# A change to a kernel

A Trainium2 kernel in raw Bass. Each change is traced through the code before it is run; then its result is given, and at the end why.

## The inputs

From the reference program:

~~~python
kernel_name = 'mk_gnn_preln_d2_gnn_r8_c8a63d'
~~~

The reference program's inputs, by name, type and shape:

~~~text
x: float32 [12500, 128]
src: int32 [400000]
dst: int32 [400000]
edge_type_8: int32 [400000]
edge_weight: float32 [400000]
L0_gnn_W1: float32 [257, 128]
L0_gnn_b1: float32 [128]
L0_gnn_W2: float32 [128, 128]
L0_gnn_b2: float32 [128]
L0_gnn_U1: float32 [256, 128]
L0_gnn_c1: float32 [128]
L0_gnn_U2: float32 [128, 128]
L0_gnn_c2: float32 [128]
L1_gnn_weight: float32 [4, 128, 128]
L1_gnn_w_comp: float32 [8, 4]
L1_gnn_root_weight: float32 [128, 128]
L1_gnn_bias: float32 [128]
~~~

## The kernel

This version passes the check below. Parts that the changes do not touch are left out, as marked.

~~~python
import concourse.bass as bass
from concourse import mybir
from contextlib import ExitStack
P = 128
GT = 4
GE = GT * P
GPI = 8
TPI = GT * GPI
PPI = GPI // 2
TURN = 2 * GPI
BATCH = 4
AHEAD = 12
HOT = 3
# ... lines 14 to 20 stand in the diff
OCT = 4
BEHIND = 11
def after(eng, sem, n):
    if not (isinstance(n, int) and n <= 0):
        eng.wait_ge(sem, n)
def there(k):
    return not (isinstance(k, int) and k < 0)
def gnn(nc, x, dst, first, last, src_cols, dst_cols, next_cols, type_cols, w, W1, b1, W2, b2, U1, c1, U2, c2,
        basis, comp_t, root, bias, out, n_real):
    fp32, bf16, i32 = mybir.dt.float32, mybir.dt.bfloat16, mybir.dt.int32
    ALU, ACT, AX = mybir.AluOpType, mybir.ActivationFunctionType, mybir.AxisListType
    NP, D = x.shape
    NT = NP // P
    ET = src_cols.shape[1]
    EP = ET * P
    ITERS = ET // TPI
    NGRP = ITERS * GPI
    NPAIR = NGRP // 2
    NB, _, _ = basis.shape
    NR = comp_t.shape[1]
    CH = 7
    NCH = NT // CH
    CW = CH * P
    CA = 4 * P
    MP = 112
    MG = NGRP // MP
    HALF = 2 * GE
    EPS = 1e-5
    LOW = 3.0e38
    FAR = 2.0 ** 20
    assert NT % (2 * CH) == 0 and 7 * MG * GE // 2 <= NP and NGRP % MP == 0 and D == P and ITERS >= 3 and NCH >= 8
    p_tab = nc.dram_tensor("p_tab", (NP, D), fp32).ap()
# ... lines 53 to 62 left out
    def sem(name):
        return ctx.enter_context(nc.semaphore(name))
    def tensors(stack, tag=""):
        def sb(name, shape, dt):
            return stack.enter_context(nc.sbuf_tensor(name + tag, shape, dt))
# ... lines 68 to 93 left out
    def marks_memory(work):
        n = MG * GE
# ... lines 96 to 98 left out
    def marks_sync(sp, m, base_b):
        dI, pI, cont, lowm, relb = m
        rows = dst[0:EP].rearrange("(p e) -> p e", p=MP)
        sp.dma_start(dI[0:MP, 1:MG * GE + 1], dst[1:EP + 1].rearrange("(p e) -> p e", p=MP)).then_inc(dst_loaded, 16)
        sp.dma_start(dI[0:MP, 0:1], rows[:, 0:1], allow_slow_non_contiguous=True).then_inc(prev_loaded, 16)
        sp.dma_start(base_b[:, :], first.partition_broadcast(P)).then_inc(base_loaded, 16)
    def marks_sync_store(sp, m, wide=False):
# ... lines 106 to 118 left out
    def marks_vector(dve, m, wide=False):
        dL = m[0][0:MP, :]
        cont, lowm, relb = (v[0:MP, :] for v in m[2:5])
        dI, pI = dL[:, 1:MG * GE + 1], dL[:, 0:MG * GE]
        g3 = lambda v: v.rearrange("p (g e) -> p g e", e=GE)
        base = g3(dI)[:, :, 0:1].to_broadcast([MP, MG, GE])
        dve.wait_ge(dst_loaded, 16)
        dve.wait_ge(prev_loaded, 16)
        nc.vector.tensor_tensor(cont, dI, pI, ALU.is_equal).then_inc(mark_step, 1)
# ... lines 128 to 132 left out
        if wide:
            dve.wait_ge(mark_step, 2)
            last = g3(dI)[:, :, GE - 1:GE].to_broadcast([MP, MG, GE])
# ... lines 136 to 141 left out
    def marks_vector_places(dve, m, base_b, relc):
# ... lines 143 to 149 left out
        nc.vector.scalar_tensor_tensor(out=g3(relc), in0=g3(dcol), scalar=shift[:, 0:1],
                                       in1=base_b[:, :].unsqueeze(2).to_broadcast([P, NGRP, GT]),
# ... lines 152 to 159 left out
    with ctx:
# ... lines 161 to 163 left out
        idx0 = keep("idx0", [P, ET], i32)
        win = keep("win", [1, NGRP], i32)
        lane = keep("lane", [P, W], fp32)
        pidx = keep("pidx", [P, 1], fp32)
# ... lines 168 to 187 left out
        with ExitStack() as ph:
# ... lines 189 to 221 left out
            with nc.Block() as block:
                @block.sync
                def _(sp):
# ... lines 225 to 232 left out
                    for k in range(NCH):
                        if k + FIRST < NCH:
                            load(k + FIRST)
                        if k + FIRST == NCH:
                            sp.dma_start(idx0[:, 0:TURN * GT], src_cols[:, 0:TURN * GT]).then_inc(idx_loaded, 16)
# ... lines 238 to 247 left out
                def _(pool):
# ... lines 249 to 252 left out
                    pool.iota(lane[:, :], pattern=[[1, W]], base=0, channel_multiplier=0,
                              allow_small_or_imprecise_dtypes=True)
                    pool.iota(pidx[:, :], pattern=[[0, 1]], base=0, channel_multiplier=1,
# ... lines 256 to 327 left out
                        dve.wait_ge(moments_done, k + 1)
                        nc.vector.scalar_tensor_tensor(out=nmr[:, k % 2, :], in0=mv[:, k % 2, :, 0], scalar=-1.0, in1=rstd[:, k % 2, :],
                                                       op0=ALU.mult, op1=ALU.mult).then_inc(scaled, 1)
                    def copy(k):
                        for j in (2 * k, 2 * k + 1):
                            dve.wait_ge(p_done, j + 1)
                            if j >= RING:
                                dve.wait_ge(p_stored[j % RING], 16 * (j // RING))
                            nc.vector.tensor_copy(pr[:, j % RING, :], psP[:, j % RING, 0:CW]).then_inc(p_copied, 1)
                    moments(0)
                    moments(1)
                    for k in range(NCH):
                        scale(k)
                        if k + 2 < NCH:
                            moments(k + 2)
                        if k >= 2:
                            copy(k - 2)
                    copy(NCH - 2)
                    copy(NCH - 1)
        consts_loaded = sem("consts_loaded")
        w1c_loaded = sem("w1c_loaded")
        agg_zeroed = sem("agg_zeroed")
        idx_ready = sem("idx_ready")
        gathered = [sem(f"gathered{n}") for n in range(GPI)]
        places_loaded = [sem(f"places_loaded{n}") for n in range(GPI // 2)]
        masks_loaded = [sem(f"masks_loaded{n}") for n in range(GPI // 2)]
        rows_loaded = [sem(f"rows_loaded{n}") for n in range(GPI // 2)]
        onehot_ready = sem("onehot_ready")
        z_done = sem("z_done")
        relu_done = sem("relu_done")
        msg_done = sem("msg_done")
# ... lines 359 to 375 stand in the diff
                def _(pool):
                    pool.dma_reset()
                    for s in sems:
                        pool.sem_clear(s)
        def max_edges(tag, again, wide=False):
            WQ = W + wide
            with ExitStack() as ph:
                sb, ps = tensors(ph, tag)
                G = sb("G", [P, GPI, GT, D], fp32)
                Qw = sb("Qw", [WQ + 1, GPI, D], fp32)
                oh = sb("oh", [WQ + 1, GPI, GE], fp32)
                Z = sb("Z", [P, 2, GE], fp32)
                R = sb("R", [P, 2, GE], fp32)
                O = sb("O", [P, 2, GE], fp32)
                E = sb("E", [P, 2, GT, W], fp32)
                pl = sb("pl", [WQ, GPI // 2, HALF], bf16)
                mk = sb("mk", [P, GPI // 2, HALF], bf16)
                idxs = sb("idxs", [P, TURN, GT], i32)
                assert NGRP % TURN == 0
# ... lines 395 to 407 stand in the diff
                    relc = sb("relc", [P, ET], bf16)
                    base_b = sb("base_b", [P, NGRP], i32)
                    ends = sb("ends", [1, NGRP], i32)
                    m = marks_memory(work[:, :])
                with nc.Block() as block:
                    @block.sync
                    def _(sp):
                        if opening:
                            marks_sync(sp, m, base_b)
                            sp.dma_start(ends[:, :], row(last)).then_inc(lasts_loaded, 16)
                            marks_sync_store(sp, m)
                            marks_sync_cols(sp, m)
                            sp.dma_start(idx0[:, TURN * GT:ET], src_cols[:, TURN * GT:ET]).then_inc(idx_loaded, 16)
                            sp.wait_ge(pad_zeroed, 1)
                            sp.dma_start(q_tab[NP:NP + W, :], zrow[:, :]).then_inc(pad_stored, 16)
                        for s in range(GPI):
                            sp.dma_start(Qw[WQ:WQ + 1, s, :], W1[2 * D:2 * D + 1, :]).then_inc(w1c_loaded, 16)
                        sp.dma_start(w2[:, :], W2).then_inc(consts_loaded, 16)
                        sp.dma_start(b1c[:, :], col(b1)).then_inc(consts_loaded, 16)
                        sp.dma_start(b2b[:, :], b2.partition_broadcast(P)).then_inc(consts_loaded, 16)
                        if wide:
                            sp.dma_start(tail[:, :], row(last)).then_inc(tail_loaded, 16)
                            sp.wait_ge(tail_loaded, 16)
                        if opening:
                            sp.wait_ge(pad_stored, 16)
                            sp.wait_ge(marks_stored, 32)
                        def step(i, s):
                            k, r = TURN * i + s, s % GPI
                            if there(k - GPI):
                                sp.wait_ge(z_done, k - GPI + 1 + (s % 2 == 0))
                            sp.nop(nofuse=True)
                            r0 = sp.value_load(win[0:1, bass.ds(k, 1)], min_val=0, max_val=NP)
                            sp.dma_start(Qw[0:W, r, :], q_tab[bass.ds(r0, W), :]).then_inc(rows_loaded[r // 2], 16)
                            if wide:
                                r1 = sp.value_load(tail[0:1, bass.ds(k, 1)], min_val=0, max_val=NP)
                                sp.dma_start(Qw[W:WQ, r, :], q_tab[bass.ds(r1, 1), :]).then_inc(rows_loaded[r // 2], 16)
                            if s % 2 == 0:
                                h = r // 2
                                sp.dma_start(oh[WQ:WQ + 1, r:r + 2, :].rearrange("p a e -> p (a e)"),
                                             row(w)[:, bass.ds(k * GE, HALF)]).then_inc(rows_loaded[h], 16)
                                if there(k - GPI):
                                    sp.wait_ge(scanned, k - GPI + 3)
                                    sp.nop(nofuse=True)
                                sp.dma_start(pl[:, h, :], marks[0, bass.ds(k * GE, HALF)].partition_broadcast(WQ)
                                             ).then_inc(places_loaded[h], 16)
                                sp.dma_start(mk[:, h, :], marks[1, bass.ds(k * GE, HALF)].partition_broadcast(P)
# ... lines 454 to 458 left out
                    def _(pool):
                        if opening:
                            pool.memset(zrow[:, :], 0.0).then_inc(pad_zeroed, 1)
                        def step(i, s):
                            k, r = TURN * i + s, s % GPI
                            if s % BATCH == 0:
                                pool.wait_ge(idx_ready, TURN // BATCH * i + s // BATCH + 1)
                                pool.nop(nofuse=True)
                            if there(k - GPI):
                                pool.wait_ge(z_done, k - GPI + 1)
                                pool.nop(nofuse=True)
                            for j in range(GT):
                                pool.indirect_dma_start(G[:, r, j, :], None, p_tab,
                                                        bass.IndirectOffsetOnAxis(ap=idxs[:, s, j:j + 1], axis=0)
                                                        ).then_inc(gathered[r], 16)
                        sweep(pool, step)
                    @block.tensor
                    def _(pe):
                        pe.wait_ge(consts_loaded, 48)
                        pe.wait_ge(w1c_loaded, 16 * GPI)
                        def z(i, s):
                            k, b, r = TURN * i + s, s % 2, s % GPI
                            n = TURN // GPI * i + s // GPI
                            pe.wait_ge(gathered[r], 16 * GT * (n + 1))
# ... lines 483 to 485 left out
                            pe.wait_ge(onehot_ready, k + 1)
                            if s % 2 == 0:
                                pe.wait_ge(rows_loaded[r // 2], 16 * (3 + 2 * wide) * (n + 1))
                            nc.tensor.matmul(psZ[:, b, :], Qw[:, r, :], oh[:, r, :], start=False, stop=True).then_inc(z_done, 1)
# ... lines 490 to 496 left out
                            ins.then_inc(back_done, 1)
                        def pick(k, b):
                            pe.wait_ge(picks_ready, k + 1)
                            for j in range(GT):
                                ins = nc.tensor.matmul(psE[:, b, 0:W], O[:, b, j * P:(j + 1) * P], E[:, b, j, :],
                                                       start=j == 0, stop=j == GT - 1)
                            ins.then_inc(picked, 1)
                        def step(i, s):
                            k = TURN * i + s
                            z(i, s)
                            if there(k - 1):
                                msg(k - 1, (s + 1) % 2)
                            if there(k - 2):
                                back(k - 2, s % 2)
                            if there(k - 3):
                                pick(k - 3, (s + 1) % 2)
                        sweep(pe, step)
                        msg(NGRP - 1, 1)
                        back(NGRP - 2, 0)
                        pick(NGRP - 3, 1)
                        back(NGRP - 1, 1)
                        pick(NGRP - 2, 0)
                        pick(NGRP - 1, 1)
                    @block.scalar
                    def _(act):
                        act.wait_ge(consts_loaded, 48)
                        def step(i, s):
                            k, b = TURN * i + s, s % 2
                            act.wait_ge(z_done, k + 1)
                            if there(k - 2):
                                act.wait_ge(msg_done, k - 1)
                            nc.scalar.activation(Z[:, b, :], psZ[:, b, :], ACT.Relu, bias=b1c[:, 0:1]).then_inc(relu_done, 1)
# ... lines 529 to 536 stand in the diff
                                for r in range(s % GPI, s % GPI + BATCH):
                                    dve.wait_ge(gathered[r], 16 * GT * (TURN // GPI * (i - 1) + s // GPI + 1))
                            nc.vector.tensor_copy(idxs[:, s:s + BATCH, :].rearrange("p s j -> p (s j)"),
                                                  idx0[:, bass.ds(k * GT, BATCH * GT)]).then_inc(idx_ready, 1)
                        def onehot(i, s):
                            k, b, r = TURN * i + s, s % 2, s % GPI
# ... lines 543 to 550 stand in the diff
                            dve.wait_ge(msg_done, k + 1)
                            dve.wait_ge(scanned, k + 1)
                            if there(k - 2):
                                dve.wait_ge(back_done, k - 1)
                            nc.vector.tensor_tensor_scan(R[:, b, :], mk[:, r // 2, b * GE:(b + 1) * GE], psM[:, b, :],
                                                         R[:, 1 - b, GE - 1:GE], ALU.add, ALU.max).then_inc(scanned, 1)
                        def picks(k, b):
                            dve.wait_ge(back_done, k + 1)
                            if there(k - 2):
                                dve.wait_ge(picked, k - 1)
# ... lines 561 to 567 stand in the diff
                            dve.wait_ge(picked, k + 1)
                            after(dve, added, k)
                            dve.nop(nofuse=True)
                            r0 = dve.value_load(win[0:1, bass.ds(k, 1)], min_val=0, max_val=NP)
                            to = aggT[:, bass.ds(r0, W)]
                            nc.vector.tensor_tensor(to, psE[:, b, 0:W], to, ALU.add).then_inc(added, 1)
                        for s in range(0, AHEAD, BATCH):
                            indices(0, s)
                        if opening:
                            marks_vector(dve, m)
                            dve.wait_ge(lasts_loaded, 16)
                            nc.vector.tensor_tensor(ends[:, :], ends[:, :], win[:, :], ALU.subtract).then_inc(pass_step, 1)
                            dve.wait_ge(pass_step, 1)
                            nc.vector.tensor_reduce(npass[0:1, 0:1], ends[:, :], AX.X, ALU.max).then_inc(pass_step, 1)
                            dve.wait_ge(pass_step, 2)
                            nc.vector.tensor_scalar(npass[0:1, 0:1], npass[0:1, 0:1], LOGW, None, ALU.logical_shift_right).then_inc(pass_step, 1)
# ... lines 584 to 590 stand in the diff
                            marks_vector_places(dve, m, base_b, relc[:, :])
                            marks_vector_lasts(dve, m, relc[:, :], relL)
                            dve.wait_ge(marks_stored, 32)
                            dve.wait_ge(idx_loaded, 32)
                        dve.wait_ge(consts_loaded, 48)
                        if not again:
                            nc.vector.memset(aggT[:, 0:NP + W], 0.0).then_inc(agg_zeroed, 1)
                            dve.wait_ge(agg_zeroed, 1)
                        def step(i, s):
                            k = TURN * i + s
                            if not (isinstance(k, int) and k + HOT >= NGRP):
                                onehot(i + (s + HOT) // TURN, (s + HOT) % TURN)
                            if s % BATCH == 0 and not (isinstance(k, int) and k + AHEAD >= NGRP):
                                indices(i + (s + AHEAD) // TURN, (s + AHEAD) % TURN)
                            if there(k - 1):
                                scan(i - (s == 0), (s + TURN - 1) % TURN)
                            if there(k - 2):
                                picks(k - 2, s % 2)
                            if there(k - 3):
                                add(k - 3, (s + 1) % 2)
                        sweep(dve, step)
                        scan(NGRP // TURN - 1, TURN - 1)
                        picks(NGRP - 2, 0)
                        add(NGRP - 3, 1)
                        picks(NGRP - 1, 1)
                        add(NGRP - 2, 0)
                        add(NGRP - 1, 1)
        win_moved = sem("win_moved")
        def move_windows(tag, relL=None, wide=False):
            with ExitStack() as ph:
                sb, _ = tensors(ph, tag)
# ... lines 622 to 624 left out
                else:
                    spare = sb("spare", [P, 7 * MG * GE // 2], fp32)
# ... lines 627 to 644 left out
        def enter():
            for eng in (nc.sync, nc.gpsimd, nc.tensor, nc.scalar, nc.vector):
                eng.nop(nofuse=True)
# ... lines 648 to 651 left out
        with nc.If(more > 1):
            enter()
            clear(mark_sems + edge_sems)
            move_windows("_w", relL, True)
            max_edges("_w", False, True)
            with nc.Fori(1, more):
                clear(mark_sems + edge_sems)
# ... lines 659 to 664 left out
        with ExitStack() as ph:
# ... lines 666 to 701 left out
            with nc.Block() as block:
# ... lines 703 to 713 left out
                def _(pool):
                    pool.wait_ge(wts_loaded, 16 * len(loads))
                    for k in range(NCH):
                        pool.wait_ge(x_again[k], 16)
                        nc.gpsimd.tensor_tensor(rows(k), rows(k), c2b[:, :].unsqueeze(1).to_broadcast([P, CH, D]), ALU.add).then_inc(x_offset, 1)
# ... lines 719 to 769 left out
                        nc.vector.tensor_tensor(rows(k), psX[:, k % 2, 0:CW].rearrange("p (t d) -> p t d", t=CH), rows(k), ALU.add).then_inc(x1_added, 1)
                    def moments(k):
                        dve.wait_ge(x1_added, k + 1)
                        for t in range(CH):
                            ins = nc.vector.bn_stats(stat2[:, k % 2, t, :], xa[:, k * CH + t, :])
                        ins.then_inc(stats2_done, 1)
                        dve.wait_ge(stats2_done, k + 1)
                        for t in range(CH):
                            ins = nc.vector.bn_aggr(mv2[:, k % 2, t, :], stat2[:, k % 2, t, :])
                        ins.then_inc(moments2_done, 1)
                    def scale(k):
                        dve.wait_ge(std2_done, k + 1)
                        if k >= 2:
                            dve.wait_ge(normed2, k - 1)
                        nc.vector.reciprocal(rs2[:, k % 2, :], std2[:, k % 2, :]).then_inc(rs2_done, 1)
                        dve.wait_ge(rs2_done, k + 1)
                        dve.wait_ge(moments2_done, k + 1)
                        nc.vector.scalar_tensor_tensor(out=nmr2[:, k % 2, :], in0=mv2[:, k % 2, :, 0], scalar=-1.0, in1=rs2[:, k % 2, :],
                                                       op0=ALU.mult, op1=ALU.mult).then_inc(scaled2, 1)
                    for k in range(NCH + 2):
                        if 0 <= k - 2 < NCH:
                            scale(k - 2)
                        if 0 <= k - 1 < NCH:
                            take(k - 1)
                            moments(k - 1)
        l1_consts = sem("l1_consts")
        l1_iota = sem("l1_iota")
        consts_kept = sem("consts_kept")
        root_loaded = sem("root_loaded")
        h2_turned = sem("h2_turned")
        h2_kept = sem("h2_kept")
# ... lines 801 to 807 stand in the diff
        hot_ready = sem("hot_ready")
        sel_ready = sem("sel_ready")
# ... lines 810 to 816 stand in the diff
                sb, ps = tensors(ph, tag)
                L1I = NGRP // GPL
                GN, SN = GPL * GT * D, 2 * 2 * GT * NB * W
                NOCT = NPAIR // OCT
                assert NGRP % GPL == 0 and L1I >= 3 and GN + SN <= NT * P
                G = hT[:, 0:GN].rearrange("p (s j d) -> p s j d", s=GPL, j=GT)
                S = [hT[:, GN:GN + SN].rearrange("p (c t b w) -> p c t b w", c=2, t=2 * GT, b=NB),
                     sb("S", [P, 2, 2 * GT, NB, W], fp32)]
                def rounds(eng, step, lead=1):
                    for i in range(lead):
                        for q in range(PPL):
                            step(i, q)
                    with eng.Fori(lead, L1I - 1) as i:
                        for q in range(PPL):
                            step(i, q)
                    for q in range(PPL):
                        step(L1I - 1, q)
                typ = sb("typ", [P, 2, TPI], i32)
                relc = sb("relc1", [P, 2, TPI], bf16)
                V = sb("V", [P, NB, D], fp32)
                compb = sb("compb", [P, NB, NR], fp32)
                rel_no = sb("rel_no", [P, NR], fp32)
                thot = sb("thot", [P, TPI, NR], fp32)
                tprod = sb("tprod", [P, TPI, NB, NR], fp32)
                hot = sb("hot", [P, 2, 2 * GT, W], fp32)
                A = sb("A", [P, 2, NB, OCT, 2 * W], fp32)
                idxs = sb("idxs1", [P, GPL, GT], i32)
                psA = ps("psA1", [P, BANKS, 2 * NB * W])
                psV = ps("psV1", [P, 2, OCT * 2 * W])
                psK = ps("psK1", [P, GE])
                psC = ps("psC1", [P, GE])
                assert W + NR + NB * NR <= GE and TPI * NB <= GE
                laneP = psK[:, 0:W]
                rel_noP = psK[:, W:W + NR]
                compP = psK[:, W + NR:W + NR + NB * NR].rearrange("p (b r) -> p b r", b=NB)
                coef = psC[:, 0:TPI * NB].rearrange("p (t b) -> p t b", b=NB)
                rooted = tag == ""
                if rooted:
                    rootw = sb("rootw", [P, D], fp32)
                    biasc = sb("biasc", [P, 1], fp32)
                    h2T = [A[:, c, :, :, :].rearrange("p b o w -> p (b o w)")[:, 0:CW] for c in range(2)]
                    psH = [psA[:, 2 * c:2 * c + 2, :].rearrange("p b n -> p (b n)") for c in range(2)]
                    psR = psV[:, :, :].rearrange("p c n -> p (c n)")
                with nc.Block() as block:
                    @block.sync
                    def _(sp):
                        if rooted:
                            sp.dma_start(rootw[:, :], root).then_inc(root_loaded, 16)
                            sp.dma_start(biasc[:, :], col(bias)).then_inc(root_loaded, 16)
# ... lines 866 to 872 stand in the diff
                                    sp.wait_ge(hot_ready, OCT * (n - 2) + OCT)
                                    sp.nop(nofuse=True)
                                sp.dma_start(typ[:, c, :], type_cols[:, bass.ds(n * TPI, TPI)]).then_inc(kinds_loaded[c], 16)
                                sp.dma_start(relc[:, c, :], relc_tab[:, bass.ds(n * TPI, TPI)]).then_inc(kinds_loaded[c], 16)
                        rounds(sp, step)
                    @block.gpsimd
                    def _(pool):
                        pool.iota(rel_no[:, :], pattern=[[1, NR]], base=0, channel_multiplier=0,
                                  allow_small_or_imprecise_dtypes=True).then_inc(l1_iota, 1)
# ... lines 882 to 888 stand in the diff
                                pool.nop(nofuse=True)
                            for s in range(2 * q, 2 * q + 2):
                                for j in range(GT):
                                    pool.indirect_dma_start(G[:, s, j, :], None, h2_tab,
                                                            bass.IndirectOffsetOnAxis(ap=idxs[:, s, j:j + 1], axis=0)
                                                            ).then_inc(l1_gathered[q], 16)
                        rounds(pool, step)
                    @block.tensor
                    def _(pe):
                        if rooted:
                            pe.wait_ge(root_loaded, 32)
                            def turn(k):
                                after(pe, h2_kept, k - 1)
                                for t in range(CH):
                                    a = k * CW + t * P
                                    ins = nc.tensor.transpose(psH[k % 2][:, t * P:(t + 1) * P], aggT[:, a:a + P], ident[:, :])
                                ins.then_inc(h2_turned, 1)
                            def root_term(k):
                                pe.wait_ge(h2_kept, k + 1)
                                after(pe, root_kept, k)
                                for a, n in ((0, CA), (CA, CW - CA)):
                                    ins = nc.tensor.matmul(psR[:, a:a + n], rootw[:, :], h2T[k % 2][:, a:a + n], start=True, stop=True)
                                ins.then_inc(root_done, 1)
                            turn(0)
                            for k in range(NCH):
                                if k + 1 < NCH:
                                    turn(k + 1)
                                root_term(k)
                            pe.wait_ge(root_kept, NCH)
                        pe.wait_ge(l1_consts, 16 * (NB + 1))
                        def sums(i, q):
                            p, b = PPL * i + q, q % BANKS
                            if there(p - BANKS):
                                pe.wait_ge(sums_copied, p - BANKS + 1)
                            pe.wait_ge(sel_ready, p + 1)
                            pe.wait_ge(l1_gathered[q], 16 * 2 * GT * (i + 1))
# ... lines 925 to 935 left out
                        def step(i, q):
                            p = PPL * i + q
                            ins = sums(i, q)
                            if q % OCT == OCT - 1 and there(p - 2 * OCT + 1):
                                ins = bases((q // OCT + 1) % 2)
                            ins.then_inc(pair_done, 1)
                        rounds(pe, step)
                        pe.wait_ge(sums_copied, NPAIR)
                        pe.wait_ge(l1_added, 2 * OCT * (NOCT - 2))
                        bases((NOCT - 1) % 2).then_inc(pair_done, 1)
                    @block.scalar
                    def _(act):
                        if rooted:
                            act.wait_ge(root_loaded, 32)
                            def keep(k):
                                act.wait_ge(h2_turned, k + 1)
                                after(act, root_done, k - 1)
                                nc.scalar.activation(h2T[k % 2], psH[k % 2][:, 0:CW], ACT.Copy).then_inc(h2_kept, 1)
                            def keep_root(k):
                                act.wait_ge(root_done, k + 1)
                                nc.scalar.activation(aggT[:, k * CW:(k + 1) * CW], psR[:, 0:CW], ACT.Identity,
                                                     bias=biasc[:, 0:1]).then_inc(root_kept, 1)
                            keep(0)
                            for k in range(NCH):
                                if k + 1 < NCH:
                                    keep(k + 1)
                                keep_root(k)
                        def step(i, q):
                            p = PPL * i + q
                            act.wait_ge(pair_done, p + 1)
                            nc.scalar.activation(A[:, q // OCT, :, q % OCT, :].rearrange("p b (u w) -> p b u w", u=2),
                                                 psA[:, q % BANKS, :].rearrange("p (u b w) -> p b u w", u=2, b=NB),
                                                 ACT.Copy).then_inc(sums_copied, 1)
                        rounds(act, step)
                    @block.vector
                    def _(dve):
                        dve.wait_ge(l1_consts, 16 * (NB + 1))
                        dve.wait_ge(l1_iota, 1)
                        nc.vector.tensor_copy(laneP, lane[:, :]).then_inc(consts_kept, 1)
# ... lines 975 to 988 stand in the diff
                            nc.vector.tensor_tensor(thot[:, :, :], typ[:, c, :].unsqueeze(2).to_broadcast([P, TPI, NR]),
                                                    rel_noP.unsqueeze(1).to_broadcast([P, TPI, NR]),
                                                    ALU.is_equal).then_inc(types_hot, 1)
                            dve.wait_ge(types_hot, n + 1)
                            for b in range(NB):
                                ins = nc.vector.tensor_tensor(tprod[:, :, b, :], thot[:, :, :],
                                                              compP[:, b, :].unsqueeze(1).to_broadcast([P, TPI, NR]), ALU.mult)
                            ins.then_inc(coef_step, 1)
                            dve.wait_ge(coef_step, 2 * n + 1)
                            nc.vector.tensor_reduce(coef[:, :, :], tprod[:, :, :, :], AX.X, ALU.add).then_inc(coef_step, 1)
                        def select(i, q):
                            p = PPL * i + q
                            c, t = q // PPI, q % PPI * 2 * GT
                            if there(p - 2):
                                dve.wait_ge(sel_ready, p - 1)
                            nc.vector.tensor_tensor(hot[:, q % 2, :, :], laneP.unsqueeze(1).to_broadcast([P, 2 * GT, W]),
                                                    relc[:, c, t:t + 2 * GT].unsqueeze(2).to_broadcast([P, 2 * GT, W]),
                                                    ALU.is_equal).then_inc(hot_ready, 1)
                            dve.wait_ge(hot_ready, p + 1)
                            dve.wait_ge(coef_step, 2 * (2 * i + c) + 2)
                            if there(p - 4):
                                dve.wait_ge(pair_done, p - 3)
                            for u in range(2):
                                a = u * GT
                                ins = nc.vector.tensor_tensor(S[q // 2 % 2][:, q % 2, a:a + GT, :, :],
                                                              hot[:, q % 2, a:a + GT, :].unsqueeze(2).to_broadcast([P, GT, NB, W]),
                                                              coef[:, t + a:t + a + GT, :].unsqueeze(3).to_broadcast([P, GT, NB, W]),
                                                              ALU.mult)
                            ins.then_inc(sel_ready, 1)
                        def add(k, o, g):
                            if rooted and isinstance(k, int) and k == 0:
                                dve.wait_ge(root_kept, NCH)
                            dve.wait_ge(pair_done, OCT * (o + 2))
                            after(dve, l1_added, k)
                            dve.nop(nofuse=True)
                            r0 = dve.value_load(win[0:1, bass.ds(k, 1)], min_val=0, max_val=NP)
# ... lines 1025 to 1036 stand in the diff
                            if there(p - BEHIND):
                                g = 2 * (q - BEHIND) + 2 * GPL
                                for u in range(2):
                                    add(2 * (p - BEHIND) + u, 2 * i + (g + u) // 8 - 4, g + u)
                        rounds(dve, step, 2)
                        for k in range(2 * (NPAIR - BEHIND), 8 * (NOCT - 2)):
                            add(k, k // 8, k)
                        for o in (NOCT - 2, NOCT - 1):
                            lasts = range(8 * o, 8 * o + 8)
                            places = [dve.value_load(win[0:1, k:k + 1], min_val=0, max_val=NP) for k in lasts]
                            dve.wait_ge(pair_done, NPAIR + (o == NOCT - 1))
                            for k, r0 in zip(lasts, places):
                                to = aggT[:, bass.ds(r0, W)]
                                after(dve, l1_added, k)
                                nc.vector.tensor_tensor(to, psV[:, k // 8 % 2, k % 8 * W:(k % 8 + 1) * W], to, ALU.add).then_inc(l1_added, 1)
        win_reset = sem("win_reset")
        more = passes()
        with nc.If(more > 1):
            enter()
            clear(mark_sems)
            with nc.Block() as block:
                @block.sync
                def _(sp):
                    sp.dma_start(win[:, :], row(first)).then_inc(win_reset, 16)
                @block.vector
                def _(dve):
                    dve.wait_ge(win_reset, 16)
                    nc.vector.tensor_scalar(win[0:1, :], win[0:1, :], -float(W), None, ALU.add).then_inc(win_moved, 1)
                    nc.vector.memset(shift[:, :], float(W)).then_inc(win_moved, 1)
            move_windows("_b")
        nc.end_ifs()
        sum_edges("")
        more = passes()
        with nc.If(more > 1):
            enter()
            with nc.Fori(1, more):
                clear(mark_sems + sum_sems)
# ... lines 1074 to 1076 left out
        with ExitStack() as ph:
# ... lines 1078 to 1084 left out
            with nc.Block() as block:
                @block.scalar
                def _(act):
                    def step(i, u):
                        k = 2 * i + u
                        if there(k - 2):
                            act.wait_ge(ra_transposed, k - 1)
                        nc.scalar.activation(ra[:, u, :], aggT[:, bass.ds(k * CW, CW)], ACT.Relu).then_inc(ra_done, 1)
                    pairs(act, step)
                @block.tensor
                def _(pe):
                    def step(i, u):
                        k = 2 * i + u
                        pe.wait_ge(ra_done, k + 1)
                        if there(k - 2):
# ... lines 1100 to 1105 left out
                def _(dve):
                    def step(i, u):
                        k = 2 * i + u
                        dve.wait_ge(ra_transposed, k + 1)
                        xc = xa[:, bass.ds(k * CH, CH), :]
# ... lines 1111 to 1113 left out
                def _(sp):
                    def step(i, u):
                        k = 2 * i + u
                        sp.wait_ge(x2_done, k + 1)
                        sp.dma_start(out_rows[:, bass.ds(k * CH, CH), :], xa[:, bass.ds(k * CH, CH), :]).then_inc(out_stored, 16)
                    pairs(sp, step)
                    sp.wait_ge(out_stored, 16 * NCH)
_INS = ['x', 'dst', 'first', 'last', 'src_cols', 'dst_cols', 'next_cols', 'type_cols', 'w', 'W1', 'b1', 'W2', 'b2', 'U1', 'c1',
        'U2', 'c2', 'basis', 'comp_t', 'root', 'bias']
def kernel(x, src, dst, edge_type_8, edge_weight, L0_gnn_W1, L0_gnn_b1, L0_gnn_W2, L0_gnn_b2, L0_gnn_U1, L0_gnn_c1,
# ... lines 1124 to 1138 left out
    ins = {
        'x': np.pad(x, ((0, n_pad - n), (0, 0))), 'dst': np.pad(dst_pad, (1, 0), constant_values=-1),
        'first': dst_pad[::GE], 'last': dst_pad[GE - 1::GE], 'src_cols': columns(padded(src, 0)), 'dst_cols': columns(dst_pad),
# ... lines 1142 to 1156 left out
~~~

## The check

Each version is built for the chip and then run in the instruction-level simulator with its race detector on. The run must end, and the outputs must be finite and agree with the reference within bounds. A version can fail by a data race, a semaphore race, a deadlock, NaN or inf, wrong values, a read of memory that it has not written, or a refusal by the build. The simulator fills memory that was never written with NaN and refuses most reads of bytes that still belong to an earlier tile.

## Change 1, to the kernel above

~~~diff
--- before.py
+++ after.py
@@ -14,7 +14,6 @@
 LOGW = 6
 W = 1 << LOGW
 GPL = 16
-LEAD = 4
 PPL = GPL // 2
 QUAD = 2
 BANKS = 4
@@ -359,17 +358,17 @@
         scanned = sem("scanned")
         back_done = sem("back_done")
         picks_ready = sem("picks_ready")
+        lane_kept = sem("lane_kept")
         picked = sem("picked")
         added = sem("added")
         tail_loaded = sem("tail_loaded")
-        place_ready = sem("place_ready")
         pad_zeroed = sem("pad_zeroed")
         pad_stored = sem("pad_stored")
         lasts_loaded = sem("lasts_loaded")
         pass_step = sem("pass_step")
-        edge_sems = [tail_loaded, place_ready, consts_loaded, w1c_loaded, agg_zeroed, idx_ready, *gathered, *rows_loaded, *places_loaded,
+        edge_sems = [tail_loaded, consts_loaded, w1c_loaded, agg_zeroed, idx_ready, *gathered, *rows_loaded, *places_loaded,
                      *masks_loaded, onehot_ready, z_done, relu_done, msg_done, scanned, back_done,
-                     picks_ready, picked, added]
+                     lane_kept, picks_ready, picked, added]
         def clear(sems):
             with nc.Block() as block:
                 @block.gpsimd
@@ -395,13 +394,14 @@
                 w2 = sb("w2", [P, D], fp32)
                 b1c = sb("b1c", [P, 1], fp32)
                 b2b = sb("b2b", [P, D], fp32)
-                place = sb("place", [P, 1], fp32)
                 if wide:
                     tail = sb("tail", [1, NGRP], i32)
                 psZ = ps("psZ", [P, 2, GE])
                 psM = ps("psM", [P, 2, GE])
                 psB = ps("psB", [P, 2, GE])
                 psE = ps("psE", [P, 2, GE])
+                laneP = [psE[:, b, W:2 * W] for b in range(2)]
+                placeP = [psE[0:WQ, b, 2 * W:2 * W + 1] for b in range(2)]
                 opening = not again and not wide
                 if opening:
                     zrow = sb("zrow", [W, D], fp32)
@@ -529,8 +529,11 @@
                         sweep(act, step)
                     @block.vector
                     def _(dve):
-                        nc.vector.tensor_scalar(place[:, :], pidx[:, :], W - 0.5, None, ALU.min).then_inc(place_ready, 1)
                         nc.vector.memset(R[:, 1, :], 0.0).then_inc(scanned, 1)
+                        for b in range(2):
+                            nc.vector.tensor_copy(laneP[b], lane[:, :]).then_inc(lane_kept, 1)
+                            nc.vector.tensor_scalar(placeP[b], pidx[0:WQ, :], W - 0.5, None, ALU.min).then_inc(lane_kept, 1)
+                        dve.wait_ge(lane_kept, 4)
                         def indices(i, s):
                             k = TURN * i + s
                             if there(k - TURN):
@@ -543,8 +546,8 @@
                             if there(k - GPI):
                                 dve.wait_ge(z_done, k - GPI + 1)
                             dve.wait_ge(places_loaded[r // 2], 16 * (TURN // GPI * i + s // GPI + 1))
-                            nc.vector.tensor_scalar(oh[0:WQ, r, :], pl[:, r // 2, b * GE:(b + 1) * GE], place[0:WQ, 0:1], None,
-                                                    ALU.is_equal).then_inc(onehot_ready, 1)
+                            nc.vector.tensor_tensor(oh[0:WQ, r, :], pl[:, r // 2, b * GE:(b + 1) * GE],
+                                                    placeP[b].to_broadcast([WQ, GE]), ALU.is_equal).then_inc(onehot_ready, 1)
                         def scan(i, s):
                             k, b, r = TURN * i + s, s % 2, s % GPI
                             dve.wait_ge(masks_loaded[r // 2], 16 * (TURN // GPI * i + s // GPI + 1))
@@ -561,7 +564,7 @@
                             nc.vector.tensor_tensor(O[:, b, :].rearrange("p (j d) -> p j d", j=GT),
                                                     psB[:, b, :].rearrange("p (j d) -> p j d", j=GT),
                                                     b2b[:, :].unsqueeze(1).to_broadcast([P, GT, D]), ALU.add)
-                            nc.vector.tensor_tensor(E[:, b, :, :], lane[:, :].unsqueeze(1).to_broadcast([P, GT, W]),
+                            nc.vector.tensor_tensor(E[:, b, :, :], laneP[b].unsqueeze(1).to_broadcast([P, GT, W]),
                                                     relL[:, bass.ds(k * GT, GT)].unsqueeze(2).to_broadcast([P, GT, W]),
                                                     ALU.is_equal).then_inc(picks_ready, 1)
                         def add(k, b):
@@ -584,7 +587,6 @@
                             dve.wait_ge(pass_step, 3)
                             nc.vector.tensor_scalar(npass[0:1, 0:1], npass[0:1, 0:1], 1.0, None, ALU.add).then_inc(pass_step, 1)
                             dve.wait_ge(pass_step, 4)
-                        dve.wait_ge(place_ready, 1)
                         for s in range(HOT):
                             onehot(0, s)
                         if opening:
@@ -801,7 +803,7 @@
         root_done = sem("root_done")
         root_kept = sem("root_kept")
         kinds_loaded = [sem(f"kinds_loaded{n}") for n in range(2)]
-        l1_idx_ready = sem("l1_idx_ready")
+        l1_idx_loaded = [sem(f"l1_idx_loaded{n}") for n in range(PPL // QUAD)]
         l1_gathered = [sem(f"l1_gathered{n}") for n in range(PPL)]
         types_hot = sem("types_hot")
         coef_step = sem("coef_step")
@@ -810,7 +812,7 @@
         pair_done = sem("pair_done")
         sums_copied = sem("sums_copied")
         l1_added = sem("l1_added")
-        sum_sems = [l1_consts, l1_iota, consts_kept, *kinds_loaded, l1_idx_ready, *l1_gathered, types_hot, coef_step, hot_ready, sel_ready, pair_done,
+        sum_sems = [l1_consts, l1_iota, consts_kept, *kinds_loaded, *l1_idx_loaded, *l1_gathered, types_hot, coef_step, hot_ready, sel_ready, pair_done,
                     sums_copied, l1_added]
         def sum_edges(tag):
             with ExitStack() as ph:
@@ -866,7 +868,18 @@
                         sp.dma_start(V[:, :, :], basis.rearrange("b i o -> i b o")).then_inc(l1_consts, 16)
                         for b in range(NB):
                             sp.dma_start(compb[:, b, :], comp_t[b, :].partition_broadcast(P)).then_inc(l1_consts, 16)
+                        def indices(p, q):
+                            sp.dma_start(idxs[:, 2 * q:2 * (q + QUAD), :].rearrange("p s j -> p (s j)"),
+                                         src_cols[:, bass.ds(p * 2 * GT, QUAD * 2 * GT)]).then_inc(l1_idx_loaded[q // QUAD], 16)
+                        for q in range(0, PPL, QUAD):
+                            indices(q, q)
                         def step(i, q):
+                            p = PPL * i + q
+                            if q % QUAD == QUAD - 1 and not (isinstance(p, int) and p + PPL >= NPAIR):
+                                for n in range(q - QUAD + 1, q + 1):
+                                    sp.wait_ge(l1_gathered[n], 16 * 2 * GT * (i + 1))
+                                sp.nop(nofuse=True)
+                                indices(p + PPL - QUAD + 1, q - QUAD + 1)
                             if q % OCT == 0:
                                 c, n = q // OCT, 2 * i + q // OCT
                                 if there(n - 2):
@@ -882,7 +895,7 @@
                         def step(i, q):
                             p = PPL * i + q
                             if q % QUAD == 0:
-                                pool.wait_ge(l1_idx_ready, (PPL // QUAD) * i + q // QUAD + 1)
+                                pool.wait_ge(l1_idx_loaded[q // QUAD], 16 * (i + 1))
                                 pool.nop(nofuse=True)
                             if there(p - PPL):
                                 pool.wait_ge(pair_done, p - PPL + 1)
@@ -975,14 +988,6 @@
                         nc.vector.tensor_copy(rel_noP, rel_no[:, :]).then_inc(consts_kept, 1)
                         nc.vector.tensor_copy(compP, compb[:, :, :]).then_inc(consts_kept, 1)
                         dve.wait_ge(consts_kept, 3)
-                        def indices(i, q):
-                            p = PPL * i + q
-                            if there(p - PPL):
-                                for n in range(q, q + QUAD):
-                                    dve.wait_ge(l1_gathered[n], 16 * 2 * GT * i)
-                            dve.nop(nofuse=True)
-                            nc.vector.tensor_copy(idxs[:, 2 * q:2 * (q + QUAD), :].rearrange("p s j -> p (s j)"),
-                                                  idx0[:, bass.ds(p * 2 * GT, QUAD * 2 * GT)]).then_inc(l1_idx_ready, 1)
                         def coefs(i, c):
                             n = 2 * i + c
                             dve.wait_ge(kinds_loaded[c], 32 * (i + 1))
@@ -1025,12 +1030,8 @@
                             to = aggT[:, bass.ds(r0, W)]
                             c = g // 8 % 2
                             nc.vector.tensor_tensor(to, psV[:, c, g % 8 * W:(g % 8 + 1) * W], to, ALU.add).then_inc(l1_added, 1)
-                        for q in range(0, LEAD, QUAD):
-                            indices(0, q)
                         def step(i, q):
                             p = PPL * i + q
-                            if q % QUAD == 0 and not (isinstance(p, int) and p + LEAD >= NPAIR):
-                                indices(i + (q + LEAD) // PPL, (q + LEAD) % PPL)
                             if q % PPI == 0:
                                 coefs(i, q // PPI)
                             select(i, q)
~~~

### Trace

1. The hunks in order.
   - `LEAD` is removed.
   - `lane_kept` is added to `edge_sems` and `place_ready` is dropped.
   - SBUF `place` goes. `laneP[b]` = `psE[:, b, W:2*W]` and `placeP[b]` = `psE[0:WQ, b, 2*W:2*W+1]` appear.
   - DVE fills both copies, and waits `lane_kept` 4.
   - `onehot` becomes a `tensor_tensor` reading `placeP[b]`.
   - `picks` reads `laneP[b]`, and the `place_ready` wait goes.
   - In `sum_edges`, `l1_idx_ready` becomes four `l1_idx_loaded` semaphores.
   - SP loads `idxs` from `src_cols`, Pool waits on them, and the DVE copies of `idx0` are removed.

2. Are the new PSUM views legal and inside a bank? `psE` is [P, 2, 512] fp32, one 2 KiB bank per b. Columns 0:64 hold the picked sums, 64:128 the lanes, 128 the place. All are fp32, written by VectorE. `onehot` has one PSUM input and one SBUF input (`pl`), and `picks` has `laneP` in PSUM and `relL` as the other input, so neither names two PSUM tensors. With W = 64, `wide` gives WQ = 65, and partition 64 gets min(64, 63.5) = 63.5 as before. Legal.

3. Who writes these bytes before the first read? Two trips of the loop give 2 copies and 2 `tensor_scalar`, each +1, and `dve.wait_ge(lane_kept, 4)` precedes every `onehot`. `lane_kept` is in `edge_sems`, so a repeated pass starts at 0. Filled and ordered.

4. Does `pick` destroy the constants? `pick` writes `psE[:, b, 0:W]` with `start=j == 0`. The Trainium skill's page "PSUM — Partial Sum Buffer" says this clears the has_written bits of the whole bank, not its data. Columns 64 to 128 keep their values.

5. Does `picks` reading `laneP[b]` meet a matmul in the same bank? At DVE step k it runs `picks(k-2)`, bank k%2, after `if there(k - 2): dve.wait_ge(picked, k - 1)` in its own numbering, which for group k-2 is `picked` ≥ k-3, so pick(k-4), the last in that bank, is complete. The next pick in that bank is pick(k-2), which waits for `picks_ready` k-1, incremented by this very instruction. The other possible one, pick(k-3), is in the other bank. This read is fenced on both sides.

6. Is `onehot` reading `placeP[b]` fenced the same way? DVE step k first runs `onehot(i + (s + HOT) // TURN, (s + HOT) % TURN)` with HOT = 3, hence group k+3 and bank (k+3)%2 = (k+1)%2. Its waits are `z_done` ≥ k-4 and `places_loaded`. Neither mentions `picked`.

7. Which pick can be live then? Step k-1 of DVE ran `picks(k-3)`, which raised `picks_ready` to k-2, and then `add(k-4)`, which waited `picked` ≥ k-3, so pick(k-4) is complete. PE's `pick(k-3)` waits `picks_ready` ≥ k-2, already met, and writes bank (k-3)%2 = (k+1)%2. DVE waits for it only in `add(k-3)`, at the end of step k.
   With numbers, k = 3: picks(0) ended in step 2. PE may run pick(0), four matmuls into `psE[:, 0, 0:64]`. DVE step 3 begins with onehot(6), s = 6, b = 0, reading `psE[0:64, 0, 128]`. Same bank, same quadrants 0 and 1.
   A middle trip, k = 20: onehot(23) reads bank 1; pick(17) writes bank 1, released by picks(17) of step 19; `picked` 18 is awaited only in add(17) of step 20.

8. Could another wait close it indirectly? PE order in step k is z(k), msg(k-1), back(k-2), pick(k-3). A wait closing the pair would need DVE to have seen something PE does after pick(k-3), such as z(k+1), giving `z_done` k+2. onehot(k+3) asks only for `z_done` k-4. Of the waits in step k-1, those that reach furthest on PE are `msg_done` k-1, `back_done` k-2 and the `picked` k-3 of step 7, all earlier on PE than pick(k-3). `places_loaded` for group k+3 comes from an SP DMA whose waits are `z_done` of groups eight back and `scanned` for an old group, also earlier. In the other direction, pick(k-3) waits only on `picks_ready` k-2, which precedes onehot(k+3). Nothing orders the two.

9. Do disjoint columns excuse it? The PSUM page says a different address in the same bank and quadrant still collides between TensorE writes and VectorE reads, with wrong data and a `PSUM_COLLISION`, and that guarding must be by bank and quadrant. Before the change `onehot` read only SBUF, so this access is new. The final three trips skip `onehot`, but nearly all earlier ones have the pair.

10. L1 index ring: is the content right? Initially q = 0, 2, 4, 6 load `idxs[:, 2q:2q+4]` from columns 8q to 8q+16. At step(i, 1), p = 8i+1, `indices(p+7, 0)` loads from column 8(8i+8), the start of round i+1. Step(i, 7) loads p+7 = 8(i+1)+6, slot 6. In the last round p+8 ≥ NPAIR, so none is issued. Contents agree.

11. L1 ordering. Pool waits `l1_idx_loaded[q // QUAD]` ≥ 16(i+1), and one DMA per round feeds each. SP overwrites only after both `l1_gathered` values reach 128(i+1), and the next round's gathers cannot start before that load, so no foreign increment meets the wait. No race there.

12. L1 deadlock? SP at step(1, 3) waits for gathers of pairs 10 and 11, which need `pair_done` 3 and 4; those use kinds block 0, already loaded. At step(1, 5) pairs 12 and 13 need `pair_done` 5 and 6, kinds block 1, loaded at step(0, 4). Each wait looks back eight pairs, behind the loaded kinds. No cycle. All four semaphores are in `sum_sems`.

13. Weighing: the L1 move closes, and so does `laneP`. The one open place is `onehot(k+3)` against `pick(k-3)`: odd HOT puts the read in exactly the bank PE is allowed to write. It is first possible at group 3 of the first sweep, before any output. The forecast is a PSUM bank conflict reported as a data race; the residual doubt is whether the two accesses are judged by bank or by byte.

Verdict before the run: it fails with a data race (chance of passing: 22 in 100).

### Result

The version failed with a data race.

~~~text
PsumBankConflict: PSUM bank conflict (core 0): PE WRITE(psE) and the earlier DVE READ(psE) both use PSUM bank 6, partitions 0-31, and nothing orders them: the earlier instruction is DVE instruction #285 and engine PE is only synchronized with DVE instructions through #284.
Prior Instruction I-4179 : DVE TensorTensor wait:S[places_loaded3]>=16 out=[dt.float32@oh_set+3072:[[4096, 64], [1, 512]]] in=[dt.bfloat16@pl_set+3072:[[4096, 64], [1, 512]], dt.float32@psE_set+128:[[1024, 64], [0, 512]]] op=AluOpType.is_equal  update:S[onehot_ready]++1
Current Instruction I-2976 :  PE Matmult wait:S[picks_ready]>=1 out=[dt.float32@psE_set:[[1024, 128], [1, 64]]] in=[dt.float32@E_set:[[512, 128], [1, 64]], dt.float32@O_set:[[1024, 128], [1, 128]]] start_tensor_calc=True stop_tensor_calc=False tile_size=(128, 128) tile_position=(0, 0) 
~~~

## Trying a fix

Step 7 found this fault. I-4179 is onehot(6), reading `placeP[0]` in bank 6 (`psE_set+128`, `places_loaded3`). I-2976 is pick(0), writing `psE_set` after `picks_ready` 1. A repair that adds no wait and keeps the PSUM operand needs a bank with no live pick, and `placeP[1 - b]` gives one.

~~~diff
--- before.py
+++ after.py
@@ -548,5 +548,5 @@
                             dve.wait_ge(places_loaded[r // 2], 16 * (TURN // GPI * i + s // GPI + 1))
                             nc.vector.tensor_tensor(oh[0:WQ, r, :], pl[:, r // 2, b * GE:(b + 1) * GE],
-                                                    placeP[b].to_broadcast([WQ, GE]), ALU.is_equal).then_inc(onehot_ready, 1)
+                                                    placeP[1 - b].to_broadcast([WQ, GE]), ALU.is_equal).then_inc(onehot_ready, 1)
                         def scan(i, s):
                             k, b, r = TURN * i + s, s % 2, s % GPI
~~~

At DVE step k, onehot(k+3) now reads bank k%2. There pick(k-4) ended before add(k-4) of step k-1, and pick(k-2) needs `picks_ready` k-1, raised only by picks(k-2) later in step k. Both copies hold the same value, so results stay equal, and no count or space changes. The main risk is a second fault in the L1 index ring, which this run may not have reached, though its waits recount cleanly. Chance of passing: 88 in 100.

The patched version passed the check.

The pass confirms that each `onehot` read that the run executed is now ordered against the `pick` writes of the bank it reads, and that the L1 index move runs with it; no run tested that hunk alone, and the patched version was not run on a chip. The patch cures the fault. It adds no wait, keeps the PSUM operand of `onehot` and gives up no part of the change.

## Why change 1 failed

The rule that decides the case is the one on the Trainium skill's page "PSUM — Partial Sum Buffer": a TensorE write and a VectorE read must be kept apart by bank and quadrant, and disjoint columns do not help. Before the change, `onehot` took its constant from the SBUF tensor `place`, so it touched no PSUM bank at all. By the same page a chip would be harmed when the two accesses overlap: status 1004 and wrong read data. No chip run is shown.

The trace in hindsight. The forecast was right. Step 7 decided it with the pair that the message prints, and step 8 ruled out an indirect order through PE's other signals. One sentence of step 2 is false as written: "All are fp32, written by VectorE" does not hold for columns 0:64, the picked sums, which TensorE's `pick` matmuls write, as step 4 says; the slip did not touch the forecast. The doubt left in step 13, whether the checker judges by bank or by byte, is settled: by bank, and the message lists partitions 0-31. Step 2's statement that `picks` has only one PSUM input rested on `relL`, whose declaration is left out. The L1 move, which steps 10 to 12 closed, also stands in the patched version.

To carry over. When a constant moves from SBUF into spare columns of a PSUM bank whose same quadrants TensorE still writes, check each reader's bank and quadrants at the moment it issues, including how many groups ahead it runs, against every matmul that its engine has released but not yet awaited.
